# A change to a kernel

A Trainium2 kernel in Tile for eight cores. Each change is traced through the code before it is run; then its result is given, and at the end why.

## The inputs

From the reference program:

~~~python
kernel_name = 'mk_flamingo_gated_d1_seqx_r8_ebb956'
~~~

The reference program's inputs, by name, type and shape, before any split over the cores:

~~~text
x: bfloat16 [32, 100, 128]
ctx_1024: bfloat16 [32, 1444, 128]
g_xattn: bfloat16 [1]
g_ffn: bfloat16 [1]
L0_xattn_Wq: bfloat16 [128, 128]
L0_xattn_Wk: bfloat16 [128, 128]
L0_xattn_Wv: bfloat16 [128, 128]
L0_xattn_Wo: bfloat16 [128, 128]
L0_xattn_bo: bfloat16 [128]
L0_ffn_router_w: bfloat16 [8, 128]
L0_ffn_w1: bfloat16 [8, 128, 256]
L0_ffn_w2: bfloat16 [8, 256, 128]
~~~

## The kernel

This version passes the check below.

~~~python
import numpy as np
from concourse import bass, mybir
from concourse.libnrt import ArmIdentity
from concourse.replica_groups import get_dma_mask_from_physical
F32 = mybir.dt.float32
BF = mybir.dt.bfloat16
ALU = mybir.AluOpType
ACT = mybir.ActivationFunctionType
ENG = mybir.EngineType
CORES = ("core_a", "core_b", "hbm")
NB, T, D, E = 4, 100, 128, 8
NK = 448
def input_shard_spec():
    return {"x": (CORES, None, None), "ctx_1024": (CORES, None, None)}
def kernel(tc, ins, outs):
    nc = tc.nc
    x, ctx, out = ins["x"], ins["ctx_1024"], outs[0]
    SCALE = float(1.0 / np.sqrt(np.float32(8)))
    SHIFT = -30.0
    uid = [0]
    with (
        tc.sbuf_pool(name="sb", bufs=1) as sb,
        tc.psum_pool(name="ps", bufs=1) as ps,
        tc.manual_schedule(engines={ENG.PE, ENG.Activation, ENG.DVE, ENG.Pool, ENG.SP}),
    ):
        def bank(k, shape, dt=F32, nb=1):
            uid[0] += 1
            n = int(np.prod(shape[1:]))
            t = ps.tile(
                [128, nb * (512 if dt == F32 else 1024)], dt, offset=2048 * k, name=f"b{k}_{uid[0]}"
            )
            v = t[0 : shape[0], 0:n]
            if len(shape) == 3:
                v = v.rearrange("p (a b) -> p a b", a=shape[1])
            elif len(shape) == 4:
                v = v.rearrange("p (a b c) -> p a b c", a=shape[1], b=shape[2])
            return v
        def S(shape, dt, nm):
            return sb.tile(shape, dt, name=nm)
        xt = S([T, 2, 2, D], BF, "xt")
        nc.sync.dma_start(
            out=xt[:].rearrange("p h j d -> p h (j d)"),
            in_=x.rearrange("b t d -> (b t d)").rearrange("(h p f) -> p h f", h=2, p=T),
        )
        ct = S([T, 4, D], BF, "ct")
        nc.scalar.dma_start(
            out=ct[:].rearrange("q r d -> q (r d)"),
            in_=ctx[:, 0:T, :].rearrange("b (p r) d -> b p (r d)", r=4),
        )
        wa = {n: S([D, D], BF, "wa" + n) for n in ["Wk", "Wq", "Wv", "Wo"]}
        nc.sync.dma_start(out=wa["Wk"][:], in_=ins["L0_xattn_Wk"][:, :])
        nc.sync.dma_start(out=wa["Wq"][:], in_=ins["L0_xattn_Wq"][:, :])
        nc.scalar.dma_start(out=wa["Wv"][:], in_=ins["L0_xattn_Wv"][:, :])
        gs = S([T, 2], BF, "gs")
        nc.sync.dma_start(out=gs[:, 0:1], in_=ins["g_xattn"][:].partition_broadcast(T))
        nc.sync.dma_start(out=gs[:, 1:2], in_=ins["g_ffn"][:].partition_broadcast(T))
        bo = S([T, D], BF, "bo")
        nc.sync.dma_start(out=bo[:], in_=ins["L0_xattn_bo"][:].partition_broadcast(T))
        rw = S([E, D], BF, "rw")
        nc.sync.dma_start(out=rw[:], in_=ins["L0_ffn_router_w"][:, :])
        nc.sync.dma_start(out=wa["Wo"][:], in_=ins["L0_xattn_Wo"][:, :])
        w1s = S([D, E, 256], BF, "w1s")
        nc.sync.dma_start(out=w1s[:], in_=ins["L0_ffn_w1"].rearrange("e d f -> d e f"))
        w2s = S([128, E, 2, D], BF, "w2s")
        nc.sync.dma_start(
            out=w2s[:].rearrange("p e c d -> p e (c d)"),
            in_=ins["L0_ffn_w2"].rearrange("e (p c) d -> p e (c d)", c=2),
        )
        warm_in = S([128, 512], BF, "warm_in")
        nc.vector.memset(warm_in[:], 0.0)
        def warm(n, k, cols=512):
            w = bank(k, [128, cols])
            for _ in range(n):
                nc.tensor.matmul(w, warm_in[:, 0:128], warm_in[:, 0:cols], start=True, stop=True)
        scr = S([1, 2], F32, "scr")
        nc.vector.memset(scr[:], 0.0)
        nc.scalar.activation(scr[:, 1:2], scr[:, 0:1], ACT.Exp)
        identb = S([128, 128], BF, "identb")
        nc.gpsimd.memset(identb[:], 1.0)
        nc.gpsimd.affine_select(
            identb[:], identb[:], pattern=[[-1, 128]], compare_op=ALU.is_equal, fill=0.0, base=0, channel_multiplier=1
        )
        tri = S([128, 64], BF, "tri")
        nc.vector.memset(tri[:], 1.0)
        for hh in range(2):
            tv = tri[64 * hh : 64 * hh + 64, :]
            nc.gpsimd.affine_select(
                tv, tv, pattern=[[1, 64]], compare_op=ALU.is_ge, fill=0.0, base=0, channel_multiplier=-1
            )
        ntri = S([128, 36], BF, "ntri")
        nc.vector.memset(ntri[:], 0.0)
        for hh in range(2):
            tv = ntri[64 * hh : 64 * hh + 64, :]
            nc.gpsimd.affine_select(
                tv, tv, pattern=[[1, 36]], compare_op=ALU.is_ge, fill=-1e30, base=0, channel_multiplier=-1
            )
        hm3 = S([128, 4, 4], F32, "hm3")
        nc.vector.memset(hm3[:], 1.0)
        nc.gpsimd.affine_select(
            hm3[:], hm3[:], pattern=[[-32, 4], [-8, 4]], compare_op=ALU.is_ge, fill=0.0, base=0, channel_multiplier=1
        )
        nc.gpsimd.affine_select(
            hm3[:], hm3[:], pattern=[[32, 4], [8, 4]], compare_op=ALU.is_ge, fill=0.0, base=7, channel_multiplier=-1
        )
        sts = S([T, 4, 2, 9], F32, "sts")
        nc.vector.memset(sts[:], 0.0)
        nc.vector.memset(sts[:, :, :, 8:9], 128.0 * 1e-5)
        ones = S([T, 2], BF, "ones")
        nc.vector.memset(ones[:], 1.0)
        mhalf = S([T, 1], F32, "mhalf")
        nc.vector.memset(mhalf[:], -0.5)
        identf = S([128, 128], F32, "identf")
        nc.vector.tensor_copy(identf[:], identb[:])
        hm = S([128, 4], F32, "hm")
        nc.vector.tensor_reduce(
            hm[:], hm3[:].rearrange("p g j -> p j g"), axis=mybir.AxisListType.X, op=ALU.max
        )
        ctT = S([D, NK], BF, "ctT")
        nc.vector.memset(ctT[:, 400:NK], 0.0)
        vx = S([128, 4, 16, 9], BF, "vx")
        nc.vector.memset(vx[:, :, :, 8:9], 1.0)
        pA = [[S([128, 828], BF, f"pA{h}{g}") for g in range(2)] for h in range(2)]
        pB = [[S([128, 288], BF, f"pB{h}{g}") for g in range(2)] for h in range(2)]
        for h in range(2):
            for g in range(2):
                nc.vector.memset(pA[h][g][:, 800:828], 0.0)
        hTs = [S([128, 2, 428], BF, f"hT{i}") for i in range(5)]
        for i in range(5):
            nc.vector.memset(hTs[i][:, :, 400:428], 0.0)
        def ln_apply(dst, src, mv, rs):
            for j in range(2):
                nc.vector.tensor_scalar(
                    dst[:, j, :], src[:, j, :], mv[:, j, 0:1], rs[:, j : j + 1], ALU.subtract, ALU.mult
                )
        def ln_bn(src, i):
            for j in range(2):
                nc.vector.bn_stats(sts[:, i, j, 0:6], src[:, j, :])
        def ln_agg(i, nm=""):
            mv = S([T, 2, 2], F32, f"mv{i}{nm}")
            for j in range(2):
                nc.vector.bn_aggr(mv[:, j, :], sts[:, i, j, :])
            return mv
        def ln_pow(mv, i, nm=""):
            rs = S([T, 2], F32, f"rs{i}{nm}")
            nc.gpsimd.tensor_tensor(rs[:], mv[:, :, 1], mhalf[:].to_broadcast([T, 2]), ALU.pow)
            return mv, rs
        xc = [S([T, 2, D], BF, f"xc{h}") for h in range(2)]
        def ln_center(h, src, mv):
            for j in range(2):
                nc.vector.tensor_scalar(xc[h][:, j, :], src[:, j, :], mv[:, j, 0:1], None, ALU.subtract)
        def ln_scale(h, dst, rs):
            for j in range(2):
                nc.vector.tensor_scalar(dst[:, j, :], xc[h][:, j, :], rs[:, j : j + 1], None, ALU.mult)
        def wtrans(n, k, eng):
            p = bank(k, [128, D], BF)
            nc.tensor.transpose(p, wa[n][:], identb[:])
            w = S([128, D], BF, n + "T")
            eng(w[:], p)
            return w[:]
        qx = [S([128, 2, 4, T], BF, f"qx{h}") for h in range(2)]
        xn = [S([T, 2, D], BF, f"xn{h}") for h in range(2)]
        def query_T(h, copy):
            px = bank(6, [128, 2, T], BF)
            for j in range(2):
                nc.tensor.transpose(px[:, j, :], xn[h][:, j, :], identb[0:T, 0:T])
            xnT = S([128, 2 * T], BF, f"xnT{h}")
            copy(xnT[:].rearrange("p (t j) -> p j t", j=2), px)
            return xnT
        def q_mm(xnT, k):
            psq = bank(k, [128, 2, T])
            nc.tensor.matmul(psq.rearrange("p b t -> p (b t)"), WqT, xnT[:], start=True, stop=True)
            return psq
        warm(6, 7)
        pst = bank(0, [128, 4, T], BF)
        for r in range(4):
            nc.tensor.transpose(pst[:, r, :], ct[:, r, :], identb[0:T, 0:T])
        nc.scalar.copy(
            ctT[:, 0:400].rearrange("p (b q r) -> p r b q", b=4, r=4), pst.rearrange("p r (b q) -> p r b q", b=4)
        )
        ln_bn(xt[:, 0, :, :], 0)
        ln10 = ln_pow(ln_agg(0), 0)
        ln_bn(xt[:, 1, :, :], 1)
        mv1 = ln_agg(1)
        WkT = wtrans("Wk", 1, nc.vector.tensor_copy)
        ln11 = ln_pow(mv1, 1)
        selg = S([128, 4, 128], BF, "selg")
        nc.gpsimd.memset(selg[:], 1.0)
        nc.gpsimd.affine_select(
            selg[:], selg[:], pattern=[[-1, 4], [0, 128]], compare_op=ALU.is_equal, fill=0.0, base=-4,
            channel_multiplier=1,
        )
        WqT = wtrans("Wq", 2, nc.scalar.copy)
        psk = bank(4, [128, NK])
        nc.tensor.matmul(psk, WkT, ctT[:], start=True, stop=True)
        kT = S([128, NK], BF, "kT")
        nc.scalar.copy(kT[:], psk)
        ln_apply(xn[0], xt[:, 0, :, :], *ln10)
        xnT0 = query_T(0, nc.vector.tensor_copy)
        WvT = wtrans("Wv", 3, nc.scalar.copy)
        ln_apply(xn[1], xt[:, 1, :, :], *ln11)
        rst = S([E, 6], F32, "rst")
        rmv = S([E, 2], F32, "rmv")
        rwc = S([E, D], F32, "rwc")
        rwT = S([D, E], F32, "rwT")
        phg = S([T, 1], F32, "phg")
        warm(1, 7)
        q0a = q_mm(xnT0, 7)
        q0b = q_mm(xnT0, 2)
        psv = bank(5, [128, 2, 2, D])
        for hf in range(2):
            for ab in range(2):
                for bi in range(2):
                    k0 = (2 * hf + bi) * T + 64 * ab
                    nc.tensor.matmul(
                        psv[64 * bi : 64 * bi + 64, hf, ab, :], ctT[:, k0 : k0 + 64], WvT, start=True, stop=True
                    )
        for i in range(2):
            nc.vector.tensor_scalar(qx[0][:, :, i, :], q0a, hm[:, i : i + 1], None, ALU.mult)
        for i in range(2, 4):
            nc.scalar.mul(qx[0][:, :, i, :], q0b, hm[:, i : i + 1])
        xnT1 = query_T(1, nc.vector.tensor_copy)
        nc.vector.bn_stats(rst[:], rw[:])
        tg = S([T, 2], F32, "tg")
        nc.scalar.activation(tg[:], gs[:], ACT.Tanh)
        nc.scalar.copy(vx[:, :, :, 0:8], psv.rearrange("p h a (n d) -> p (h a) n d", d=8))
        def stile(k):
            uid[0] += 1
            return ps.tile([128, 2, 512], F32, offset=2048 * k, name=f"s{uid[0]}")
        def scores(h, gp, which, k):
            s = stile(k)
            for gi in range(2):
                g = 2 * gp + gi
                r = slice(32 * g, 32 * g + 32)
                if which == 1:
                    nc.tensor.matmul(
                        s[:, gi, 0:144].rearrange("p (j t) -> p j t", j=4), identb[:],
                        ntri[:].unsqueeze(1).to_broadcast([128, 4, 36]), start=True, stop=False,
                    )
            for gi in range(2):
                g = 2 * gp + gi
                r = slice(32 * g, 32 * g + 32)
                for bi in range(2):
                    k0 = (2 * h + bi) * T
                    o = slice(64 * bi, 64 * bi + 64)
                    if which == 0:
                        nc.tensor.matmul(
                            s[o, gi, 0:400], kT[r, k0 : k0 + 64],
                            qx[h][r, bi, :, :].rearrange("p j t -> p (j t)"), start=True, stop=True,
                        )
                    else:
                        nc.tensor.matmul(
                            s[o, gi, 0:144], kT[r, k0 + 64 : k0 + 128], qx[h][r, bi, :, 64:T],
                            start=False, stop=True,
                        )
            return s
        def expo(h, gp, which, s):
            n = 400 if which == 0 else 144
            p = (pA if which == 0 else pB)[h][gp]
            nc.scalar.activation(
                p[:, 0 : 2 * n].rearrange("p (g f) -> p g f", g=2), s[:, :, 0:n], ACT.Exp, scale=SCALE, bias=SHIFT
            )
        def mask(h, gp):
            v = pA[h][gp][:, 0:800].rearrange("p (g t) -> p g t", g=8)[:, :, 0:64]
            nc.vector.tensor_tensor(v, v, tri[:].unsqueeze(1).to_broadcast([128, 8, 64]), ALU.mult)
        def pv(h, gp, ab, y):
            y3 = y[:, :, 0:459].rearrange("p b (n c) -> p b n c", n=3)
            for hh in range(8):
                hd = gp * 8 + hh
                c = slice(9 * hd, 9 * hd + 9)
                for bi in range(2):
                    if ab == 0:
                        rr = slice(64 * bi, 64 * bi + 64)
                        nc.tensor.matmul(
                            y3[:, bi, :, c], pA[h][gp][rr, hh * T : hh * T + 128],
                            vx[rr, 2 * h, hd, :].unsqueeze(1).to_broadcast([64, 3, 9]), start=(hd == 0), stop=False,
                        )
                    else:
                        rr = slice(64 * bi, 64 * bi + 36)
                        nc.tensor.matmul(
                            y3[64:T, bi, :, c], pB[h][gp][rr, hh * 36 : hh * 36 + 36],
                            vx[rr, 2 * h + 1, hd, :].unsqueeze(1).to_broadcast([36, 3, 9]), start=False, stop=False,
                        )
        def pv_close(h, y):
            for bi in range(2):
                rr = slice(64 * bi, 64 * bi + 64)
                nc.tensor.matmul(
                    y[:, bi, 144:153], pA[h][0][rr, 0:128], vx[rr, 2 * h, 0, :], start=False, stop=True
                )
        rD = S([T, 2, 2, 16], F32, "rD")
        yn = [S([T, 2, D], BF, f"yn{h}") for h in range(2)]
        yT = [S([128, T, 2], BF, f"yT{h}") for h in range(2)]
        x1 = [S([T, 2, D], F32, f"x1{h}") for h in range(2)]
        x2 = [S([T, 2, D], BF, f"x2{h}") for h in range(2)]
        x2T = [S([128, 2, T], BF, f"x2T{h}") for h in range(2)]
        x1F = [S([128, 2, T], F32, f"x1F{h}") for h in range(2)]
        yv = lambda p: p[0:T, :, 0:144].rearrange("p b (h n) -> p b h n", n=9)
        def norm_a(h, pyf):
            nc.vector.reciprocal(rD[:, h, :, :], yv(pyf)[:, :, :, 8])
        def norm_b(h, pyf):
            nc.vector.tensor_tensor(
                yn[h][:].rearrange("p b (n d) -> p b n d", d=8), yv(pyf)[:, :, :, 0:8],
                rD[:, h, :, :].unsqueeze(3).to_broadcast([T, 2, 16, 8]), ALU.mult,
            )
        def y_T(h, k, copy):
            p = bank(k, [128, 2, T], BF)
            for bi in range(2):
                nc.tensor.transpose(p[:, bi, :], yn[h][:, bi, :], identb[0:T, 0:T])
            copy(yT[h][:].rearrange("p t j -> p (t j)"), p.rearrange("p b t -> p (b t)"))
        def wo(h, k):
            p = bank(k, [T, 2, D])
            for j in range(2):
                nc.tensor.matmul(p[:, j, :], yT[h][:, :, j], WoT, start=True, stop=True)
            return p
        def resid(h, p):
            nc.vector.scalar_tensor_tensor(x1[h][:], p, tg[:, 0:1], xb[:, h, :, :], ALU.mult, ALU.add)
        def x1_T(h, k, copy):
            p = bank(k, [128, 2, T])
            for j in range(2):
                nc.tensor.transpose(p[:, j, :], x1[h][:, j, :], identf[0:T, 0:T])
            copy(x1F[h][:], p)
        def x2_T(h, k, copy):
            p = bank(k, [128, 2, T], BF)
            for j in range(2):
                nc.tensor.transpose(p[:, j, :], x2[h][:, j, :], identb[0:T, 0:T])
            copy(x2T[h][:], p)
        rt = [dict(
            m8=S([T, 2, 8], F32, f"m8{h}"), dl=S([T, 2], F32, f"dl{h}"),
            th=S([T, 2], F32, f"th{h}"), s=S([T, 2, E], F32, f"s{h}"), q=S([T, 2, E], F32, f"q{h}"),
        ) for h in range(2)]
        bc = lambda ap: ap.to_broadcast([T, 2, E])
        def logits(h, k):
            lg = bank(k, [T, 2, E])
            for j in range(2):
                nc.tensor.matmul(lg[:, j, :], x1F[h][:, j, :], rwT[:], start=True, stop=True)
            return lg
        def router_a(h, lg, rs):
            r = rt[h]
            for j in range(2):
                nc.vector.max(r["m8"][:, j, :], lg[:, j, :])
            for j in range(2):
                nc.vector.tensor_scalar(
                    r["dl"][:, j : j + 1], r["m8"][:, j, 0:1], r["m8"][:, j, 1:2], rs[:, j : j + 1],
                    ALU.subtract, ALU.mult,
                )
        def router_q(h, lg):
            r = rt[h]
            nc.vector.tensor_tensor(r["s"][:], lg, bc(r["m8"][:, :, 1:2]), ALU.is_ge)
            nc.vector.tensor_tensor(r["q"][:], lg, bc(r["m8"][:, :, 0:1]), ALU.is_equal)
            nc.vector.scalar_tensor_tensor(r["q"][:], r["q"][:], 2.0, r["s"][:], ALU.mult, ALU.subtract)
        def router_pool(h, lg, rs):
            r = rt[h]
            tt = nc.gpsimd.tensor_tensor
            for j in range(2):
                nc.vector.max(r["m8"][:, j, :], lg[:, j, :])
            tt(r["dl"][:], r["m8"][:, :, 0], r["m8"][:, :, 1], ALU.subtract)
            tt(r["dl"][:], r["dl"][:], rs[:], ALU.mult)
            nc.vector.tensor_tensor(r["s"][:], lg, bc(r["m8"][:, :, 1:2]), ALU.is_ge)
            nc.vector.tensor_tensor(r["q"][:], lg, bc(r["m8"][:, :, 0:1]), ALU.is_equal)
            tt(r["q"][:], r["q"][:], r["q"][:], ALU.add)
            tt(r["q"][:], r["q"][:], r["s"][:], ALU.subtract)
        def router_pool2(h):
            r = rt[h]
            tt = nc.gpsimd.tensor_tensor
            tt(r["q"][:], r["q"][:], bc(r["th"][:].unsqueeze(2)), ALU.mult)
            tt(wg[h][:], r["q"][:], r["s"][:], ALU.add)
        def router_b(h):
            r = rt[h]
            nc.scalar.activation(r["th"][:], r["dl"][:], ACT.Tanh, scale=0.5)
        wgz = S([T, 2, 128], F32, "wgz")
        nc.gpsimd.memset(wgz[:], 0.0)
        wg = [S([T, 2, E], F32, "wg0")[:], wgz[:, :, 0:E]]
        def router_c(h):
            r = rt[h]
            for j in range(2):
                nc.vector.scalar_tensor_tensor(
                    wg[h][:, j, :], r["q"][:, j, :], r["th"][:, j : j + 1], r["s"][:, j, :], ALU.mult, ALU.add
                )
        wgT = S([128, 2 * T], BF, "wgT")
        gb = S([128, 4, 200], BF, "gb")
        def gate_T(k, copy):
            p = bank(k, [128, 2, T])
            for j in range(2):
                nc.tensor.transpose(p[:, j, :], wgz[:, j, :], identf[0:T, 0:T])
            copy(wgT[:], p.rearrange("p j t -> p (j t)"))
        def flag(k):
            p = bank(k, [128, 2])
            nc.tensor.matmul(p, flb[:].to_broadcast([T, 128]), ones[:], start=True, stop=True)
            nc.scalar.copy(fl[:], p[0:T])
        def gate_bc(i, k):
            p = bank(k, [128, 2, 200])
            for e in range(2):
                nc.tensor.matmul(p[:, e, :], selg[:, 2 * i + e, :], wgT[:], start=True, stop=True)
            return p
        def gate_ev(i, p):
            nc.scalar.copy(gb[:, 2 * i : 2 * i + 2, :], p)
        def mm1(h, ep, between=None):
            p = stile(2 * (ep % 2))
            for ei in range(2):
                for c in range(2):
                    nc.tensor.matmul(
                        p[:, ei, c * 200 : c * 200 + 200],
                        w1s[:, 2 * ep + ei, :].rearrange("p (f c) -> p c f", c=2)[:, c, :],
                        x2T[h][:].rearrange("p j t -> p (j t)"),
                        start=True, stop=True,
                    )
                if between and ei == 0:
                    between()
            return p
        def gelu(u, p):
            nc.scalar.activation(hTs[u % 5][:, :, 0:400], p[:, :, 0:400], ACT.Gelu)
        def gate(u, i, n):
            v = hTs[u % 5][:, i % 2 : i % 2 + n, 0:400].rearrange("p e (c t) -> p e c t", c=2)
            g = gb[:, i : i + n, :].unsqueeze(2).to_broadcast([128, n, 2, 200])
            nc.vector.tensor_tensor(v, v, g, ALU.mult)
        def mm2g(u, pa, i):
            h, ep = units[u]
            for c in range(2):
                for j in range(2):
                    o = c * 200 + j * T
                    nc.tensor.matmul(
                        pa[:, j, :], hTs[u % 5][:, i, o : o + 128], w2s[:, 2 * ep + i, c, :],
                        start=(u == 6 and i == c == j == 0), stop=False,
                    )
        def mm2(u, between=None):
            h, ep = units[u]
            p = bank(4 + u % 2, [128, 2, 2, D])
            for ei in range(2):
                for j in range(2):
                    for c in range(2):
                        o = c * 200 + j * T
                        nc.tensor.matmul(
                            p[:, ei, j, :], hTs[u % 5][:, ei, o : o + 128], w2s[:, 2 * ep + ei, c, :],
                            start=(c == 0), stop=(c == 1),
                        )
                    if between and ei == j == 0:
                        between()
            return p
        prod = [S([T, 2, 2, D], BF, f"prod{i}") for i in range(6)]
        ob = [S([T, 256], BF, f"ob{h}") for h in range(2)]
        def comb(u, p):
            h, ep = units[u]
            w = wg[h][:, :, 2 * ep : 2 * ep + 2].rearrange("p j e -> p e j").unsqueeze(3)
            nc.vector.tensor_tensor(prod[u][:], p[0:T], w.to_broadcast([T, 2, 2, D]), ALU.mult)
        def acc(u, pa):
            for ei in range(2):
                nc.tensor.matmul(
                    pa.rearrange("p j d -> p (j d)"), identb[0:T, :],
                    prod[u][:, ei, :, :].rearrange("p j d -> p (j d)"),
                    start=(u == 0 and ei == 0), stop=(u in (3, 4) and ei == 1),
                )
        def final(h, pa):
            nc.vector.scalar_tensor_tensor(
                ob[h][:].rearrange("p (j d) -> p j d", j=2), pa[0:T], phg[:], x1[h][:], ALU.mult, ALU.add
            )
        every = [[S([T, 8, 256], BF, f"every{i}{h}") for h in range(2)] for i in range(2)]
        fl = S([T, 2], BF, "fl")
        flags = S([T, 8, 2], BF, "flags")
        outv = out.rearrange("b t d -> (b t d)").rearrange("(r h p f) -> h p r f", r=8, h=2, p=T)
        cuts = [
            [slice(0, T)],
            [slice(0, 36), slice(36, 68), slice(68, T)],
        ]
        def send_to_0(cc, recvs, h):
            ev = every[0][h][:]
            n = 128
            place = {ArmIdentity(k, n=n).logical: ArmIdentity(k, n=n).pa for k in range(n)}
            masks = lambda to, r: get_dma_mask_from_physical(place[to + r].phys, place[to].phys)
            for arm in tc.SwitchCoreId([ENG.Pool, ENG.SP], n=n):
                r = arm.logical % 8
                to = arm.logical - r
                for recv, c in zip(recvs, cuts[h]) if r else ():
                    cc.remote_dma(
                        ev[c, r, :], ob[h][c, :], remote_sem=recv, pid=place[to].pnc,
                        routing_id=place[to].rid, dma_engine_mask=masks(to, r),
                    )
                if r == 0:
                    nc.gpsimd.tensor_copy(ev[:, 0, :], ob[h][:])
                    inc = sum(bin(masks(to, q)).count("1") for q in range(1, 8))
                    for recv, c in zip(recvs, cuts[h]):
                        cc.wait_inc(recv, inc, acquire=[ev[c]])
                        nc.sync.dma_start(out=outv[h][c], in_=ev[c])
        def send_all(cc, recv, h):
            ev = every[1][h][:]
            inc = cc.remote_dma_broadcast_einops(ev, ob[h][:], remote_sem=recv, repeat="R p f -> S p R f")
            cc.wait_inc(recv, inc, acquire=[ev])
            nc.sync.dma_start(out=outv[h], in_=ev)
        def collective(i, n):
            outs_ = [every[i][h][:] for h in range(2)]
            outs_ += [flags[0:1]] if i == 0 else []
            return tc.collective(replica_groups=[list(range(8))], shared_outs=outs_, sems=n)
        def slow(h, k):
            neg = S([T, T], F32, f"neg{h}")
            nc.gpsimd.memset(neg[:], 0.0)
            nc.gpsimd.affine_select(
                neg[:], neg[:], pattern=[[-1, T]], compare_op=ALU.is_ge, fill=-1e30, base=0, channel_multiplier=1
            )
            sV = S([T, D], BF, f"sV{h}")
            sS = S([T, 4, T], F32, f"sS{h}")
            sP = S([T, 4, T], BF, f"sP{h}")
            sPT = S([T, 4, T], BF, f"sPT{h}")
            sm = S([T, 3, 4], F32, f"sm{h}")
            X = mybir.AxisListType.X
            for bi in range(2):
                k0 = (2 * h + bi) * T
                p = bank(k, [T, D])
                nc.tensor.matmul(p, ctT[:, k0 : k0 + T], WvT, start=True, stop=True)
                nc.vector.tensor_copy(sV[:], p)
                for g in range(4):
                    r = slice(32 * g, 32 * g + 32)
                    p = bank(k, [T, 4, T])
                    for i in range(4):
                        nc.tensor.matmul(
                            p[:, i, :], qx[h][r, bi, i, :], kT[r, k0 : k0 + T], start=True, stop=True
                        )
                    nc.vector.tensor_tensor(
                        sS[:], p, neg[:].unsqueeze(1).to_broadcast([T, 4, T]), ALU.add
                    )
                    nc.vector.tensor_reduce(sm[:, 0, :], sS[:], axis=X, op=ALU.max)
                    nc.vector.tensor_tensor(
                        sS[:], sS[:], sm[:, 0, :].unsqueeze(2).to_broadcast([T, 4, T]), ALU.subtract
                    )
                    nc.scalar.activation(sP[:], sS[:], ACT.Exp, scale=SCALE)
                    nc.vector.tensor_reduce(sm[:, 1, :], sP[:], axis=X, op=ALU.add)
                    nc.vector.reciprocal(sm[:, 2, :], sm[:, 1, :])
                    p = bank(k, [T, 4, T], BF)
                    for i in range(4):
                        nc.tensor.transpose(p[:, i, :], sP[:, i, :], identb[0:T, 0:T])
                    nc.vector.tensor_copy(sPT[:], p)
                    p = bank(k, [T, 4, 8])
                    for i in range(4):
                        c0 = (4 * g + i) * 8
                        nc.tensor.matmul(p[:, i, :], sPT[:, i, :], sV[:, c0 : c0 + 8], start=True, stop=True)
                    nc.vector.tensor_tensor(
                        yn[h][:, bi, 32 * g : 32 * g + 32].rearrange("p (n d) -> p n d", d=8), p,
                        sm[:, 2, :].unsqueeze(2).to_broadcast([T, 4, 8]), ALU.mult,
                    )
            y_T(h, k, nc.vector.tensor_copy)
            resid(h, wo(h, k))
            x1_T(h, k, nc.vector.tensor_copy)
            ln_bn(x1[h], 2 + h)
            mv, rs = ln_pow(ln_agg(2 + h, "s"), 2 + h, "s")
            ln_apply(x2[h], x1[h], mv, rs)
            x2_T(h, k, nc.vector.tensor_copy)
            lg = logits(h, k)
            router_a(h, lg, rs)
            router_b(h)
            router_q(h, lg)
            router_c(h)
            sH = S([128, 2, 200], BF, f"sH{h}")
            sA = S([T, 2, D], F32, f"sA{h}")
            for e in range(E):
                p = bank(k, [128, 2, 200])
                for c in range(2):
                    nc.tensor.matmul(
                        p[:, c, :], w1s[:, e, :].rearrange("p (f c) -> p c f", c=2)[:, c, :],
                        x2T[h][:].rearrange("p j t -> p (j t)"), start=True, stop=True,
                    )
                nc.scalar.activation(sH[:], p, ACT.Gelu)
                p = bank(k, [T, 2, D])
                for j in range(2):
                    for c in range(2):
                        nc.tensor.matmul(
                            p[:, j, :], sH[:, c, j * T : j * T + T], w2s[:, e, c, :], start=(c == 0), stop=(c == 1)
                        )
                for j in range(2):
                    w = wg[h][:, j, e : e + 1]
                    if e == 0:
                        nc.vector.tensor_scalar(sA[:, j, :], p[:, j, :], w, None, ALU.mult)
                    else:
                        nc.vector.scalar_tensor_tensor(sA[:, j, :], p[:, j, :], w, sA[:, j, :], ALU.mult, ALU.add)
            final(h, sA[:])
        warm(2, 3)
        a00 = scores(0, 0, 0, 0)
        expo(0, 0, 0, a00)
        a01 = scores(0, 1, 0, 2)
        expo(0, 1, 0, a01)
        q1 = q_mm(xnT1, 7)
        qs1 = S([128, 2, T], BF, "qs1")
        nc.vector.tensor_copy(qs1[:], q1)
        b00 = scores(0, 0, 1, 4)
        expo(0, 0, 1, b00)
        for i in range(4):
            nc.vector.tensor_scalar(qx[1][:, :, i, :], qs1[:], hm[:, i : i + 1], None, ALU.mult)
        warm(2, 6)
        b01 = scores(0, 1, 1, 0)
        expo(0, 1, 1, b01)
        pwo = bank(6, [128, D], BF)
        nc.tensor.transpose(pwo, wa["Wo"][:], identb[:])
        warm(1, 7)
        mask(0, 0)
        WoTt = S([128, D], BF, "WoT")
        WoT = WoTt[:]
        nc.vector.tensor_copy(WoT, pwo)
        mask(0, 1)
        bt = S([T, D], F32, "bt")
        xb = S([T, 2, 2, D], F32, "xb")
        nc.gpsimd.tensor_scalar(bt[:], bo[:], tg[:, 0:1], None, ALU.mult)
        nc.gpsimd.tensor_tensor(
            xb[:].rearrange("p h j d -> p (h j) d"), bt[:].unsqueeze(1).to_broadcast([T, 4, D]),
            xt[:].rearrange("p h j d -> p (h j) d"), ALU.add,
        )
        a10 = scores(1, 0, 0, 2)
        expo(1, 0, 0, a10)
        a11 = scores(1, 1, 0, 4)
        expo(1, 1, 0, a11)
        y0 = stile(6)
        pv(0, 0, 0, y0)
        pv(0, 1, 0, y0)
        pv(0, 0, 1, y0)
        pv(0, 1, 1, y0)
        pv_close(0, y0)
        b10 = scores(1, 0, 1, 0)
        expo(1, 0, 1, b10)
        b11 = scores(1, 1, 1, 2)
        expo(1, 1, 1, b11)
        warm(1, 4)
        nc.vector.bn_aggr(rmv[:], rst[:])
        nc.vector.tensor_scalar(phg[:], tg[:, 1:2], 0.5, None, ALU.mult)
        nc.vector.tensor_scalar(rwc[:], rw[:], rmv[:, 0:1], None, ALU.subtract)
        mask(1, 0)
        norm_a(0, y0)
        norm_b(0, y0)
        mask(1, 1)
        y_T(0, 7, nc.vector.tensor_copy)
        nc.scalar.activation(scr[:, 1:2], scr[:, 0:1], ACT.Gelu)
        y1 = stile(4)
        pv(1, 0, 0, y1)
        psr = bank(6, [128, E])
        nc.tensor.transpose(psr, rwc[:], identf[0:E, 0:E])
        nc.vector.tensor_copy(rwT[:], psr)
        o0 = wo(0, 0)
        warm(1, 1)
        resid(0, o0)
        pv(1, 1, 0, y1)
        pv(1, 0, 1, y1)
        x1_T(0, 7, nc.scalar.copy)
        pv(1, 1, 1, y1)
        pv_close(1, y1)
        ln_bn(x1[0], 2)
        mv20 = ln_agg(2)
        mv20, rs20 = ln_pow(mv20, 2)
        nm20 = S([T, 2], F32, "nm20")
        nc.vector.tensor_scalar(nm20[:], mv20[:, :, 0], -1.0, None, ALU.mult)
        for j in range(2):
            nc.scalar.activation(xc[0][:, j, :], x1[0][:, j, :], ACT.Identity, bias=nm20[:, j : j + 1])
        norm_a(1, y1)
        flk = S([T, 2, 64], F32, "flk")
        flm = S([T, 64], F32, "flm")
        rDf = rD[:].rearrange("p h b n -> p (h b n)")
        nc.gpsimd.tensor_scalar(flk[:, 0, :], rDf, 1e-33, None, ALU.is_ge)
        nc.gpsimd.tensor_scalar(flk[:, 1, :], rDf, 1e32, None, ALU.is_le)
        nc.gpsimd.tensor_tensor(flm[:], flk[:, 0, :], flk[:, 1, :], ALU.mult)
        ln_scale(0, x2[0], rs20)
        norm_b(1, y1)
        warm(3, 1)
        x2_T(0, 6, nc.scalar.copy)
        lg0 = logits(0, 3)
        y_T(1, 7, nc.scalar.copy)
        router_a(0, lg0, rs20)
        router_b(0)
        router_q(0, lg0)
        units = [(h, ep) for h in range(2) for ep in range(4)]
        pH = {}
        pH[0] = mm1(*units[0])
        o1 = wo(1, 5)
        gelu(0, pH[0])
        resid(1, o1)
        pH[1] = mm1(*units[1])
        gelu(1, pH[1])
        ln_bn(x1[1], 3)
        mv21 = ln_agg(3)
        mv21, rs21 = ln_pow(mv21, 3)
        ln_center(1, x1[1], mv21)
        x1_T(1, 7, nc.vector.tensor_copy)
        flb = S([T, 1], BF, "flb")
        n = 32
        while n > 1:
            nc.gpsimd.tensor_tensor(flm[:, 0:n], flm[:, 0:n], flm[:, n : 2 * n], ALU.mult)
            n //= 2
        nc.gpsimd.tensor_tensor(flb[:], flm[:, 0:1], flm[:, 1:2], ALU.mult)
        pa = [ps.tile([128, 2, D], F32, offset=2048 * (6 + h), name=f"pa{h}")[:] for h in range(2)]
        pW = {}
        pH[2] = mm1(*units[2])
        gelu(2, pH[2])
        ln_scale(1, x2[1], rs21)
        router_c(0)
        pH[3] = mm1(*units[3])
        gelu(3, pH[3])
        pW[0] = mm2(0, lambda: x2_T(1, 7, nc.vector.tensor_copy))
        comb(0, pW[0])
        lg1 = logits(1, 6)
        lgs = S([T, 2, E], F32, "lgs")
        nc.scalar.copy(lgs[:], lg1)
        pH[4] = mm1(*units[4])
        gelu(4, pH[4])
        flag(7)
        router_pool(1, lgs, rs21)
        router_b(1)
        router_pool2(1)
        exchange = collective(0, 1 + len(cuts[0]) + len(cuts[1]))
        cc = exchange.__enter__()
        inc = cc.remote_dma_broadcast_einops(flags[0:1], fl[0:1], remote_sem=cc.sems[0], repeat="R p f -> S p R f")
        cc.wait_inc(cc.sems[0], inc, acquire=[flags[0:1]])
        pW[1] = mm2(1)
        comb(1, pW[1])
        pH[5] = mm1(*units[5])
        gelu(5, pH[5])
        acc(0, pa[0])
        pH[6] = mm1(*units[6])
        gelu(6, pH[6])
        pW[2] = mm2(2)
        comb(2, pW[2])
        pW[3] = mm2(3)
        comb(3, pW[3])
        gate_T(7, nc.scalar.copy)
        pH[7] = mm1(*units[7])
        gelu(7, pH[7])
        acc(1, pa[0])
        acc(2, pa[0])
        pg = [gate_bc(i, i) for i in range(2)]
        acc(3, pa[0])
        final(0, pa[0])
        send_to_0(cc, cc.sems[1:2], 0)
        gate_ev(0, pg[0])
        gate_ev(1, pg[1])
        gate(6, 0, 2)
        gate(7, 2, 1)
        gate(7, 3, 1)
        pW[5] = mm2(5)
        for ei in range(2):
            for j in range(2):
                nc.scalar.mul(prod[5][:, ei, j, :], pW[5][0:T, ei, j, :], wg[1][:, j, 2 + ei : 3 + ei])
        pW[4] = mm2(4)
        comb(4, pW[4])
        fls = S([1, 1], F32, "fls")
        fli = S([1, 1], mybir.dt.int32, "fli")
        nc.vector.tensor_reduce(fls[:], flags[0:1, :, 0], axis=mybir.AxisListType.X, op=ALU.add)
        nc.vector.tensor_scalar(fli[:], fls[:], -8.0 * T, None, ALU.add)
        for u in (6, 7):
            for i in range(2):
                mm2g(u, pa[1], i)
        acc(5, pa[1])
        acc(4, pa[1])
        final(1, pa[1])
        send_to_0(cc, cc.sems[2:], 1)
        exchange.__exit__(None, None, None)
        fv = nc.values_load(fli[0:1, 0:1], engines=[ENG.PE, ENG.Activation, ENG.DVE, ENG.Pool, ENG.SP])
        with tc.If(fv != 0, preferred_fallthrough_block=False):
            for h in range(2):
                slow(h, 6)
            with collective(1, 2) as cc:
                for h in range(2):
                    send_all(cc, cc.sems[h], h)
~~~

## The check

Each version is built for the chip and then run in the instruction-level simulator with its race detector on. The run must end, and the outputs must be finite and agree with the reference within bounds. A version can fail by a data race, a semaphore race, a deadlock, NaN or inf, wrong values, a read of memory that it has not written, or a refusal by the build. The simulator fills memory that was never written with NaN and refuses most reads of bytes that still belong to an earlier tile. Tile gives a tile its slot at its first write; tiles of one tag take their slots in the order in which the code first writes them, while other ready work may be reordered; a deadlock over slots is found when the kernel is built.

## Change 1, to the kernel above

~~~diff
--- before.py
+++ after.py
@@ -629,11 +629,10 @@
         nc.tensor.transpose(psr, rwc[:], identf[0:E, 0:E])
         nc.vector.tensor_copy(rwT[:], psr)
         o0 = wo(0, 0)
-        warm(1, 1)
+        warm(2, 1)
         resid(0, o0)
         pv(1, 1, 0, y1)
         pv(1, 0, 1, y1)
-        x1_T(0, 7, nc.scalar.copy)
         pv(1, 1, 1, y1)
         pv_close(1, y1)
         ln_bn(x1[0], 2)
@@ -644,6 +643,7 @@
         for j in range(2):
             nc.scalar.activation(xc[0][:, j, :], x1[0][:, j, :], ACT.Identity, bias=nm20[:, j : j + 1])
         norm_a(1, y1)
+        x1_T(0, 7, nc.vector.tensor_copy)
         flk = S([T, 2, 64], F32, "flk")
         flm = S([T, 64], F32, "flm")
         rDf = rD[:].rearrange("p h b n -> p (h b n)")
@@ -652,13 +652,12 @@
         nc.gpsimd.tensor_tensor(flm[:], flk[:, 0, :], flk[:, 1, :], ALU.mult)
         ln_scale(0, x2[0], rs20)
         norm_b(1, y1)
-        warm(3, 1)
+        warm(2, 1)
         x2_T(0, 6, nc.scalar.copy)
-        lg0 = logits(0, 3)
-        y_T(1, 7, nc.scalar.copy)
+        lg0 = logits(0, 7)
+        y_T(1, 3, nc.scalar.copy)
         router_a(0, lg0, rs20)
         router_b(0)
-        router_q(0, lg0)
         units = [(h, ep) for h in range(2) for ep in range(4)]
         pH = {}
         pH[0] = mm1(*units[0])
@@ -671,7 +670,7 @@
         mv21 = ln_agg(3)
         mv21, rs21 = ln_pow(mv21, 3)
         ln_center(1, x1[1], mv21)
-        x1_T(1, 7, nc.vector.tensor_copy)
+        x1_T(1, 5, nc.vector.tensor_copy)
         flb = S([T, 1], BF, "flb")
         n = 32
         while n > 1:
@@ -683,10 +682,11 @@
         pH[2] = mm1(*units[2])
         gelu(2, pH[2])
         ln_scale(1, x2[1], rs21)
+        router_q(0, lg0)
         router_c(0)
         pH[3] = mm1(*units[3])
         gelu(3, pH[3])
-        pW[0] = mm2(0, lambda: x2_T(1, 7, nc.vector.tensor_copy))
+        pW[0] = mm2(0, lambda: x2_T(1, 5, nc.vector.tensor_copy))
         comb(0, pW[0])
         lg1 = logits(1, 6)
         lgs = S([T, 2, E], F32, "lgs")
~~~

### Trace

1. The diff in order.
   - `warm(1, 1)` becomes `warm(2, 1)` after `o0`: PE, bank 1.
   - `x1_T(0, 7, nc.scalar.copy)` leaves its place between the `pv(1, ...)` calls. It returns after `norm_a(1, y1)` with `nc.vector.tensor_copy`: PE, DVE, bank 7, `x1F[0]`.
   - `warm(3, 1)` becomes `warm(2, 1)`: bank 1.
   - `logits(0, 3)` becomes `logits(0, 7)`, and `y_T(1, 7, ...)` becomes `y_T(1, 3, ...)`: banks 3 and 7 swap.
   - `router_q(0, lg0)` moves from before `mm1(*units[0])` to after `ln_scale(1, x2[1], rs21)`: a longer life for `lg0`.
   - `x1_T(1, 7, ...)` becomes bank 5, and so does the `x2_T(1, 7, ...)` inside `mm2(0, ...)`.

2. Warm-ups. Each matmul writes 128 x 512 fp32, which is 2048 bytes, exactly bank 1. The last real user of bank 1 before the first is `b10 = scores(1, 0, 1, 0)`, a two-bank tile over banks 0 and 1, read by `expo(1, 0, 1, b10)`. `wo(0, 0)` already has to follow that reader on bank 0. The output `o0` lies in bank 0 alone, so `resid(0, o0)` on DVE does not meet the PE writes in bank 1. The next real user is `mm1(*units[0])` on `stile(0)`, later on the same PE queue. Only the count of repeats changes.

3. Move of `x1_T(0, 7)`. Who writes its source? `resid(0, o0)` writes `x1[0]` earlier in code order. Who held bank 7? `y_T(0, 7, nc.vector.tensor_copy)`, whose copy into `yT[0]` comes before `wo(0, 0)`, which needs it. The new PE order is `pv(1,1,0)`, `pv(1,0,1)`, `pv(1,1,1)`, `pv_close`, then two transposes. The new DVE order is `ln_bn`, `ln_agg`, `nm20`, `norm_a(1, y1)`, then the copy. Can these two queues block each other? `norm_a(1)` needs only the pv matmuls, which precede the transposes on PE. The copy needs the transposes, which need only `x1[0]`. No edge points back.

4. Operands of that copy. The source is `bank(k, [128, 2, T])` fp32, 200 of 512 columns. The destination `x1F[0]` is `[128, 2, T]` F32 in SBUF. VectorE may read PSUM, and there is one tensor input. The first reader of `x1F[0]` is `logits(0, 7)`, later in the code. `rwT`, its other operand, was written by DVE from `psr` before this stretch.

5. Is bank 7 free for `logits(0, 7)`? The tile before it there is the `x1_T(0, 7)` output, whose only reader is the DVE copy, and `logits` consumes that copy's result anyway. So the data dependency and the slot dependency are the same edge. Before `logits` on PE stands `x2_T(0, 6)`, which needs `x2[0]` from `ln_scale(0, x2[0], rs20)`. That follows the copy on DVE, and its `rs20` comes from Pool and `xc[0]` from ACT. Neither waits on anything after `x2_T`. No cycle appears. Bank 6 was last `psr`, already copied out.

6. `y_T(1, 3)`. The tile is `[128, 1024]` BF, 2048 bytes, bank 3 only. Its predecessor there is `b11 = scores(1, 1, 1, 2)`, banks 2 and 3, read by `expo(1, 1, 1, b11)` long before; `pv(1, 1, 1, y1)` already consumes the resulting `pB`. Its successor there is `mm1(*units[1])` with `2 * (1 % 2)` = 2, again banks 2 and 3. Between them the ACT copy writes `yT[1]`, which `wo(1, 5)` reads before `mm1(*units[1])` on PE. The copy sits ahead of `router_b(0)` and `gelu(0)` on ACT, and nothing it needs stands behind it. This closes.

7. The longer life of `lg0` is the likeliest trap. Does anything write bank 7 between `logits(0, 7)` and the moved `router_q(0, lg0)`? The PE writes in that span are `y_T(1, 3)`: 3; `mm1(0)`: 0 and 1; `wo(1, 5)`: 5; `mm1(1)`: 2 and 3; `x1_T(1, 5)`: 5; `mm1(2)`: 0 and 1. None is bank 7. The line `pa = [ps.tile(... offset=2048 * (6 + h) ...)` names bank 7 for `pa[1]`, but a tile takes its slot at its first write. The first write to `pa[1]` is `mm2g(6, pa[1], 0)` near the end. The next writer of bank 7 is `flag(7)`, after `router_q` in code order, so its first write must follow that DVE read.

8. Is `router_q` still before its consumers? It writes `rt[0]["s"]` and `rt[0]["q"]`, first read by `router_c(0)`, the very next line. It reads `m8`, written by `router_a(0, lg0, rs20)`. `router_b(0)` uses only `dl` and `th`. `router_pool` works on `rt[1]`. Each `tensor_tensor` in `router_q` takes one PSUM input and one SBUF input, which respects the limit the Trainium skill's PSUM page gives of one PSUM tensor input per VectorE instruction.

9. Bank 5 for half 1. In order: `y1 = stile(4)` (4 and 5), read last by `norm_b(1, y1)`; `wo(1, 5)` read by `resid(1, o1)`; `x1_T(1, 5)` read by its DVE copy; `x2_T(1, 5)` read by its DVE copy; `mm2(1)`, bank 4 + 1 = 5. `x1_T(1)` needs `x1[1]`, which `resid(1)` writes by reading that `wo` tile, so the bank is free whenever the data is ready. Then PE waits for the DVE copy before `x2_T` writes; DVE reaches that copy after `ln_center(1)`, which waits on nothing later on PE.

10. The callback inside `mm2(0)`. `bank(4 + 0 % 2)` is bank 4. After `ei == j == 0` both c steps are done, so the group at `p[:, 0, 0, :]` has closed. The transposes then write bank 5, a different 2 KiB bank, so they cannot clear `has_written` bits of bank 4. `x2[1]` comes from `ln_scale(1, ...)`, which precedes `router_q` on DVE. `router_q` needs `lg0`, already produced, and `router_c` needs `th` from ACT, queued before `gelu(0)`. The copy comes before `comb(0)` on DVE, and `comb` waits for `mm2(0)`, whose remaining matmuls do not wait for the copy. No cycle.

11. Same-bank engine meetings: `lg0` in bank 7 is read by DVE while PE uses other banks, so the skill's bank collision rule is not met. `logits(1, 6)` follows `x2_T(0, 6)`, whose ACT copy feeds `mm1(0)`. No semaphore or collective line changes.

12. Weighing: no step found a fault. The riskiest new access is the late `router_q(0, lg0)` read of bank 7. It is closed by `x1_T(1, 5, ...)` leaving that bank and by `flag(7)` coming after it. The forecast is that the version ends with the same values as before.

Verdict before the run: it passes the check (chance of passing: 93 in 100).

### Result

The version passed the check.

## Why change 1 passed

A near version deadlocked:

~~~text
concourse.bass_interp.DeadlockException: Deadlock detected!
Tile s40_615 (needed by I-616, InstMatmult from kernel.py::400) is waiting for a slot of tag 'offset=4096 bytes=4096 bufs=1 align_bytes=32' of pool 'ps' (bufs=1); live tiles on the bytes of that tag's free slots: b3_36_593.
If tiles on the same bytes must be live at the same time, give one of them other bytes, for example with offset= or a larger ring window.
Core 0, ins I-617, InstMatmult from kernel.py::400 deadlocked waiting for instruction I-616, InstMatmult from kernel.py::400 to start in instruction I-617
[cut]
~~~

From that version to this one:

~~~diff
--- before.py
+++ after.py
@@ -655,6 +655,6 @@
         warm(2, 1)
         x2_T(0, 6, nc.scalar.copy)
-        lg0 = logits(0, 3)
-        y_T(1, 7, nc.scalar.copy)
+        lg0 = logits(0, 7)
+        y_T(1, 3, nc.scalar.copy)
         router_a(0, lg0, rs20)
         router_b(0)
@@ -671,5 +671,5 @@
         mv21, rs21 = ln_pow(mv21, 3)
         ln_center(1, x1[1], mv21)
-        x1_T(1, 7, nc.vector.tensor_copy)
+        x1_T(1, 5, nc.vector.tensor_copy)
         flb = S([T, 1], BF, "flb")
         n = 32
@@ -687,5 +687,5 @@
         pH[3] = mm1(*units[3])
         gelu(3, pH[3])
-        pW[0] = mm2(0, lambda: x2_T(1, 7, nc.vector.tensor_copy))
+        pW[0] = mm2(0, lambda: x2_T(1, 5, nc.vector.tensor_copy))
         comb(0, pW[0])
         lg1 = logits(1, 6)
~~~

The weakest place is the long life of `lg0`. Moving `router_q(0, lg0)` below `ln_scale(1, x2[1], rs21)` keeps the logits bank live across every PE write between. The message says that tile `s40_615`, at offset 4096 with 4096 bytes (banks 2 and 3), waits while `b3_36_593` is live. Counting `uid` by code order, 36 is `lg0`, 37 `y_T`, 38 `mm1(*units[0])`, 39 `wo(1, 5)`, 40 `mm1(*units[1])`. So the near version's `logits(0, 3)` held bank 3 against that `mm1`.

The rest of the ring is read from the code, since the message is cut. On DVE `router_q` stands behind the copy of `x1_T(1, ...)`, whose transposes stand behind `mm1(*units[1])` on PE. The kernel before the change also used bank 3, but ran `router_q` before `mm1(*units[0])`.

Here `logits(0, 7)` frees bank 3, and `y_T(1, 3)` is copied out by ACT before `wo(1, 5)`. `x1_T(1, 5)` must leave bank 7 too: kept there, its transposes would wait for `router_q`, which waits behind their copy (not run). The deciding rule, from the message, is that a tile gets no slot while a live tile holds its bytes; the engine order is the code's.

On a chip. No chip run of this version is shown, and a pass in the simulator leaves that open.

The trace in hindsight. The forecast was right. Step 7 decided it: it asked what writes bank 7 while `lg0` lives and listed `mm1(1)` on banks 2 and 3 and `x1_T(1, 5)` on bank 5, with `flag(7)` the next writer of bank 7, after `router_q`. A recount of the six PE writes agrees. Step 6 closes the other half, the early release of bank 3 by the ACT copy. Step 12 names `x1_T(1, 5, ...)` and `flag(7)` but leaves out that `lg0` itself had to leave bank 3, which the near run shows. The pass settles, for this build and simulator, the doubts about cycles in steps 3, 5, 9 and 10.

To carry over. When a read of a PSUM tile is moved later under a fixed per-engine order, list every tile first written on those banks before the moved read, and check whether that read stands behind work that itself waits for one of those tiles.
